# Completion signalling for the copies of the first tile's transposed rows out of PSUM

A Trainium2 kernel in raw Bass for eight cores, reviewed for correctness before it was run.

## The reference

~~~python
import numpy as np
import jax
import jax.numpy as jnp
def _softmax(x, axis=-1):
    return jax.nn.softmax(x, axis=axis)
def _gelu(x):
    return jax.nn.gelu(x, approximate=True)
def _silu(x):
    return jax.nn.silu(x)
def _sigmoid(x):
    return jax.nn.sigmoid(x)
def _layernorm(x, axis=-1, eps=1e-5):
    m = jnp.mean(x, axis=axis, keepdims=True)
    v = jnp.var(x, axis=axis, keepdims=True)
    return (x - m) / jnp.sqrt(v + eps)
def _scatter_add(tgt, idx, src, axis=0):
    return tgt.at[idx].add(src)
def _segment_sum(src, seg, n):
    return jax.ops.segment_sum(src, seg, n)
kernel_name = 'mk_seq_preln_d1_jaxref_1024_c8040d'
def setup_inputs(seed: int = 0):
    np.random.seed(seed)
    _w = jnp.asarray
    def _L0_attn_setup():
        import jax, jax.numpy as jnp
        import numpy as np
        HEAD = 8
        BLOCK = 64
        D_MODEL = 1024
        key = jax.random.key(seed)
        ks = jax.random.split(key, 9)
        d = D_MODEL
        s = 0.02
        return {'src': jax.random.normal(ks[0], (4, 4096, d), dtype=jnp.float32), 'Wq': jax.random.normal(ks[1], (d, d), dtype=jnp.float32) * s, 'bq': jax.random.normal(ks[2], (d,), dtype=jnp.float32) * s, 'Wk': jax.random.normal(ks[3], (d, d), dtype=jnp.float32) * s, 'bk': jax.random.normal(ks[4], (d,), dtype=jnp.float32) * s, 'Wv': jax.random.normal(ks[5], (d, d), dtype=jnp.float32) * s, 'bv': jax.random.normal(ks[6], (d,), dtype=jnp.float32) * s, 'Wo': jax.random.normal(ks[7], (d, d), dtype=jnp.float32) * s, 'bo': jax.random.normal(ks[8], (d,), dtype=jnp.float32) * s}
    _L0_attn_in = _L0_attn_setup()
    def _L0_ffn_setup():
        import jax, jax.numpy as jnp
        import numpy as np
        import math
        BETA = 0.9
        THRESHOLD = 1.0
        NUM_STEPS = 5
        ALPHA = 2.0
        @jax.custom_vjp
        def spike_fn(u):
            return (u > 0).astype(u.dtype)
        def _spike_fwd(u):
            return (spike_fn(u), u)
        def _spike_bwd(u, g):
            s = jnp.pi / 2.0 * ALPHA * u
            return (g * (ALPHA / 2.0) / (1.0 + s * s),)
        spike_fn.defvjp(_spike_fwd, _spike_bwd)
        key = jax.random.key(seed)
        k1, k2, k3 = jax.random.split(key, 3)
        n_embd = 1024
        x = jax.random.normal(k1, (4, 2048, n_embd), dtype=jnp.float32)
        W_fc = jax.random.normal(k2, (4 * n_embd, n_embd), dtype=jnp.float32) / math.sqrt(n_embd)
        W_proj = jax.random.normal(k3, (n_embd, 4 * n_embd), dtype=jnp.float32) / math.sqrt(4 * n_embd)
        return {'x': x, 'W_fc': W_fc, 'W_proj': W_proj}
    _L0_ffn_in = _L0_ffn_setup()
    _d = {
        "L0_attn_src": _L0_attn_in["src"],
        "L0_attn_Wq": _L0_attn_in["Wq"],
        "L0_attn_bq": _L0_attn_in["bq"],
        "L0_attn_Wk": _L0_attn_in["Wk"],
        "L0_attn_bk": _L0_attn_in["bk"],
        "L0_attn_Wv": _L0_attn_in["Wv"],
        "L0_attn_bv": _L0_attn_in["bv"],
        "L0_attn_Wo": _L0_attn_in["Wo"],
        "L0_attn_bo": _L0_attn_in["bo"],
        "L0_ffn_W_fc": _L0_ffn_in["W_fc"],
        "L0_ffn_W_proj": _L0_ffn_in["W_proj"],
    }
    _x0 = _d["L0_attn_src"]
    _d["L0_attn_src"] = jax.random.normal(jax.random.fold_in(jax.random.key(seed), 1), (8, 2048, 1024), dtype=_x0.dtype)
    del _x0
    return _d
def reference(L0_attn_src, L0_attn_Wq, L0_attn_bq, L0_attn_Wk, L0_attn_bk, L0_attn_Wv, L0_attn_bv, L0_attn_Wo, L0_attn_bo, L0_ffn_W_fc, L0_ffn_W_proj):
    def _L0_attn_ref(src, Wq, bq, Wk, bk, Wv, bv, Wo, bo):
        import jax, jax.numpy as jnp
        import numpy as np
        HEAD = 8
        BLOCK = 64
        D_MODEL = 1024
        B, S, D = src.shape
        H, bs = (HEAD, BLOCK)
        dk = D // H
        nb = S // bs
        q = (src @ Wq + bq).reshape(B, nb, bs, H, dk)
        k = (src @ Wk + bk).reshape(B, nb, bs, H, dk)
        v = (src @ Wv + bv).reshape(B, nb, bs, H, dk)
        scores = jnp.einsum('bnqhd,bnkhd->bhnqk', q, k) * dk ** (-0.5)
        probs = jax.nn.softmax(scores, axis=-1)
        out = jnp.einsum('bhnqk,bnkhd->bnqhd', probs, v).reshape(B, S, D)
        return out @ Wo + bo
    def _L0_ffn_ref(x, W_fc, W_proj):
        import jax, jax.numpy as jnp
        import numpy as np
        import math
        BETA = 0.9
        THRESHOLD = 1.0
        NUM_STEPS = 5
        ALPHA = 2.0
        @jax.custom_vjp
        def spike_fn(u):
            return (u > 0).astype(u.dtype)
        def _spike_fwd(u):
            return (spike_fn(u), u)
        def _spike_bwd(u, g):
            s = jnp.pi / 2.0 * ALPHA * u
            return (g * (ALPHA / 2.0) / (1.0 + s * s),)
        spike_fn.defvjp(_spike_fwd, _spike_bwd)
        h = jnp.square(jax.nn.relu(jnp.einsum('bsd,fd->bsf', x, W_fc)))
        y = jnp.einsum('bsf,df->bsd', h, W_proj)
        def step(mem, _):
            reset = jax.lax.stop_gradient(spike_fn(mem - THRESHOLD))
            mem_new = BETA * mem + y - reset * THRESHOLD
            spk = spike_fn(mem_new - THRESHOLD)
            return (mem_new, spk)
        mem0 = jnp.zeros_like(y)
        _, spks = jax.lax.scan(step, mem0, None, length=NUM_STEPS)
        return jnp.sum(spks, axis=0) / NUM_STEPS
    x = L0_attn_src
    x = x + _L0_attn_ref(_layernorm(x, axis=-1), L0_attn_Wq, L0_attn_bq, L0_attn_Wk, L0_attn_bk, L0_attn_Wv, L0_attn_bv, L0_attn_Wo, L0_attn_bo)
    x = x + _L0_ffn_ref(_layernorm(x, axis=-1), L0_ffn_W_fc, L0_ffn_W_proj)
    return x
~~~

## The kernel before

This version failed with a semaphore race:

~~~text
SemaphoreRace: PE (I-248) waits for semaphore $165 free_x >= 2, which can be met by Activation (I-5754) (incremented it to 2) and also by DVE (I-4541) (incremented it to 3): on hardware the wait may pass after either.
~~~

~~~python
from contextlib import ExitStack
import numpy as np
import concourse.bass as bass
import concourse.mybir as mybir
from concourse.bass_utils import run_bass_kernel_spmd
F32 = mybir.dt.float32
BF16 = mybir.dt.bfloat16
ALU = mybir.AluOpType
AX = mybir.AxisListType
ACT = mybir.ActivationFunctionType
T = 2048
D = 1024
F = 4096
DKS = float(128 ** (-0.5))
EPS = 1e-5
BETA = 0.9
THRESHOLD = 1.0
NUM_STEPS = 5
def spikes(y):
    f = np.float32
    mem, total = f(0.0), 0
    for _ in range(NUM_STEPS):
        reset = f(THRESHOLD) if mem - f(THRESHOLD) > 0 else f(0.0)
        mem = f(f(f(BETA) * mem) + y) - reset
        total += bool(mem - f(THRESHOLD) > 0)
    return total
def spike_levels():
    levels = []
    for k in range(1, NUM_STEPS + 1):
        lo, hi = np.float32(0.0), np.float32(4.0)
        while np.nextafter(lo, hi) < hi:
            mid = np.float32((np.float64(lo) + np.float64(hi)) / 2)
            if spikes(mid) >= k:
                hi = mid
            else:
                lo = mid
        levels.append(float(lo))
    return levels
def qk_keys(p, heads=range(8)):
    return [(kind, p, h) for h in heads for kind in "qk"]
def v_keys(p):
    return [("v", p, tt, half) for half in range(2) for tt in range(4)]
EARLY_UP = 21
def block_keys(b):
    if b == -1:
        return qk_keys(0)
    if b == 0:
        return qk_keys(1, range(4)) + v_keys(0) + qk_keys(1, range(4, 8)) + v_keys(1)
    if b < 3:
        return qk_keys(b + 1) + v_keys(b + 1)
    return [("up", 0, fc) for fc in range(EARLY_UP)]
BY_BLOCKS = (0, 3)
FIRST_SCORES = (-1, 10)
def scores_four(b, s):
    if (b, s) == FIRST_SCORES:
        return 0, 0
    return (b, s // 8) if b >= 0 and s in (0, 8) and (b, s) != (0, 0) else None
def softmax_pair(b, s):
    slots = [0, 4, 8, 12 if b == 0 else 11]
    return slots.index(s) if b >= 0 and s in slots else None
def turn_p_pair(b, s):
    slots = [2, 6, 10, 14 if b == 0 else 13] if b in BY_BLOCKS else [5, 9, 14, 17]
    return slots.index(s) if b >= 0 and s in slots else None
def values_four(b, s):
    slots = [16, 24] if b == 0 else [14 if b in BY_BLOCKS else 13, 18]
    return slots.index(s) if b >= 0 and s in slots else None
HALVED = 3
WARM, WARM_ASK, WARM_AGAIN = 30, 7, 6
def main_order():
    keys = []
    for b in range(-1, 4):
        keys += block_keys(b)
        if b >= 0:
            keys += [("o", b, tt, half) for tt in range(4) for half in range(2)]
    keys += [("up", 0, fc) for fc in range(EARLY_UP, 32)]
    for t in range(1, 4):
        keys += [("up", t, fc) for fc in range(32)]
    return {k: n for n, k in enumerate(keys)}
LN_STATS, LN_RSTD, LN_SCALE, LN_BLOCKS = 0, 1, 2, 3
EARLY_TURNS = (8, 11, 13, 15)
def ln_unit(b, s, step):
    if b == -1:
        return 4 + EARLY_TURNS.index(s - step + 3) if s - step + 3 in EARLY_TURNS else None
    first, apart = (13, 4) if b == 0 else (3, 4)
    n, rest = divmod(s - first - step, apart)
    return 4 * (b + 2) + n if b <= 2 and rest == 0 and 0 <= n < 4 else None
def ln_turn(b, s):
    return ln_unit(b, s, 3) if b == -1 else None
BY_DMA = 8
LAST = [(2, 0, 512), (2, 512, 512), (3, 0, 512), (3, 512, 256), (3, 768, 256)]
def turn_order():
    keys = [("x", 0)]
    for b in range(-1, 4):
        for s in range(len(block_keys(b))):
            if (i := ln_turn(b, s)) is not None:
                keys.append(("x", i))
            if b not in BY_BLOCKS and (j := turn_p_pair(b, s)) is not None:
                keys.append(("pt", b, j))
    return {k: n for n, k in enumerate(keys)}
def build_nc():
    nc = bass.Bass("TRN2", target_bir_lowering=False)
    x_h = nc.dram_tensor("x", [T, D], F32, kind="ExternalInput").ap()
    wq_h = nc.dram_tensor("Wq", [8, 128, 1024], F32, kind="ExternalInput").ap()
    wk_h = nc.dram_tensor("Wk", [8, 128, 1024], F32, kind="ExternalInput").ap()
    wv_h = nc.dram_tensor("Wv", [2, 128, 4096], F32, kind="ExternalInput").ap()
    wo_h = nc.dram_tensor("Wo", [128, 8192], F32, kind="ExternalInput").ap()
    bias_h = nc.dram_tensor("bqkv", [128, 24], F32, kind="ExternalInput").ap()
    bo_h = nc.dram_tensor("bo", [D], F32, kind="ExternalInput").ap()
    w1_h = nc.dram_tensor("Wfc", [8, 128, 4096], F32, kind="ExternalInput").ap()
    w2_h = nc.dram_tensor("Wpr", [8, 128, 4096], F32, kind="ExternalInput").ap()
    out_h = nc.dram_tensor("out", [T, D], F32, kind="ExternalOutput").ap()
    x2_h = nc.dram_tensor("x2", [T, D], F32, kind="Internal").ap()
    ctx = ExitStack()
    e = ctx.enter_context
    base = (nc.sbuf_base + 63) // 64 * 64
    def at(name, offset, cols, dtype):
        return nc.alloc_sbuf_tensor_at(name, [128, cols], dtype, offset=base + offset)
    W1A, WQ, WK, WV, WO = 0, 49152, 65536, 81920, 98304
    WORK = 114688
    wq_sb = at("wq_sb", WQ, 8192, BF16)
    wk_sb = at("wk_sb", WK, 8192, BF16)
    wv_sb = at("wv_sb", WV, 8192, BF16)
    wo_sb = at("wo_sb", WO, 8192, BF16)
    xnt = [at(f"xnt_{i}", WORK + 8192 * i, 4096, BF16) for i in range(2)]
    q_sb = at("q_sb", WORK + 16384, 4096, BF16)
    k_sb = at("k_sb", WORK + 24576, 4096, BF16)
    V_AT, ATTN_AT = WORK + 32768, WORK + 40960
    v_sb = at("v_sb", V_AT, 4096, BF16)
    attn_sb = at("attn_sb", ATTN_AT, 4096, BF16)
    p_sb = [at(f"p_sb_{i}", WORK + 57344 + 1024 * i, 512, BF16) for i in range(2)]
    pt_sb = [at(f"pt_sb_{i}", WORK + a, 512, BF16) for i, a in enumerate([59392, 60416, 58368, 96256])]
    bo_sb = at("bo_sb", WORK + 61440, 1024, F32)
    h_sb = [at(f"h_sb_{i}", WORK + 1024 * i, 512, BF16) for i in range(32)]
    xn2t = at("xn2t", WORK + 49152, 4096, BF16)
    blk = [at("blk_0", W1A + 32768, 4096, BF16), at("blk_1", WORK, 4096, BF16),
           at("blk_2", WORK + 57344, 4096, BF16)]
    w1_at = [W1A + 8192 * i for i in range(6)] + [WQ, WQ + 8192]
    w2_at = [WK, WK + 8192, WV, WV + 8192, V_AT, ATTN_AT, WO, WO + 8192]
    w1_sb = [at(f"w1_sb_{i}", a, 4096, BF16) for i, a in enumerate(w1_at)]
    w2_sb = [at(f"w2_sb_{i}", a, 4096, BF16) for i, a in enumerate(w2_at)]
    xs = [at(f"xs_{i}", W1A + 32768 + 4096 * i, 1024, F32) for i in range(4)]
    xl = [at(f"xl_{i}", WORK + 65536 + 4096 * i, 1024, F32) for i in range(2)]
    xr = [at(f"xr_{i}", WORK + 73728 + 4096 * i, 1024, F32) for i in range(4)]
    xn = [at(f"xn_{i}", WORK + 90112 + 2048 * i, 1024, BF16) for i in range(2)]
    e_sb = at("e_sb", WORK + 94208, 512, F32)
    acc_sb = at("acc_sb", WORK + 94208, 1024, BF16)
    SMALL = WORK + 97280
    ident = at("ident", SMALL, 128, BF16)
    bias_sb = at("bias_sb", SMALL + 256, 24, F32)
    bqs_sb = at("bqs_sb", SMALL + 352, 8, F32)
    eps_sb = at("eps_sb", SMALL + 384, 1, F32)
    stat = [at(f"stat_{i}", SMALL + 416 + 64 * i, 12, F32) for i in range(2)]
    mv = [at(f"mv_{i}", SMALL + 544 + 32 * i, 2, F32) for i in range(2)]
    lnv = [at(f"lnv_{i}", SMALL + 608 + 32 * i, 1, F32) for i in range(2)]
    rstd = [at(f"rstd_{i}", SMALL + 672 + 32 * i, 1, F32) for i in range(2)]
    nmax = at("nmax", SMALL + 736, 8, F32)
    ssum = at("ssum", SMALL + 768, 8, F32)
    rsum = at("rsum", SMALL + 800, 8, F32)
    table_sb = at("table_sb", SMALL + 832, 1, F32)
    ps_m = [e(nc.psum_tensor(f"ps_m{i}", [128, 512], F32)) for i in range(3)]
    ps_t = e(nc.psum_tensor("ps_t", [128, 1024], BF16))
    ps_y = [e(nc.psum_tensor(f"ps_y{i}", [128, 1024], F32)) for i in range(2)]
    ps_s = ps_y[0]
    ps_v = ps_y[1]
    ps_x = [None] + [y.bitcast(BF16) for y in (ps_y[0][:, 512:1024], ps_v[:, 0:512], ps_v[:, 512:1024])]
    def sem(name):
        return e(nc.semaphore(name))
    ld_xr = [sem(f"ld_xr{i}") for i in range(4)]
    ld_xs = [sem(f"ld_xs{i}") for i in range(4)]
    ld_xl = [sem(f"ld_xl{i}") for i in range(2)]
    ld_bias, ld_bo, ld_wo = sem("ld_bias"), sem("ld_bo"), sem("ld_wo")
    ld_wq = [sem(f"ld_wq{i}") for i in range(8)]
    ld_wk = [sem(f"ld_wk{i}") for i in range(8)]
    ld_wv = [sem(f"ld_wv{i}") for i in range(2)]
    ld_w1 = [sem(f"ld_w1{i}") for i in range(8)]
    ld_w2 = [sem(f"ld_w2{i}") for i in range(8)]
    st_x2 = [sem(f"st_x2{i}") for i in range(4)]
    st_out = [sem(f"st_out{i}") for i in range(4)]
    st_last = sem("st_last")
    full_m = [sem(f"full_m{i}") for i in range(3)]
    free_m = [sem(f"free_m{i}") for i in range(3)]
    full_t, free_t = sem("full_t"), sem("free_t")
    full_x, free_x = sem("full_x"), sem("free_x")
    ve_blk = sem("ve_blk")
    ld_turn = [sem(f"ld_turn{i}") for i in range(2)]
    full_s, free_s = sem("full_s"), sem("free_s")
    full_v, free_v = sem("full_v"), sem("free_v")
    full_y, free_y = sem("full_y"), sem("free_y")
    ac_ln, ac_rstd, ac_exp = sem("ac_ln"), sem("ac_rstd"), sem("ac_exp")
    ve_var, ve_xn, ve_p, ve_sq = sem("ve_var"), sem("ve_xn"), sem("ve_p"), sem("ve_sq")
    ve_pt = sem("ve_pt")
    ve_bqs, ve_eps, ve_out = sem("ve_bqs"), sem("ve_eps"), sem("ve_out")
    ve_c = sem("ve_c")
    gp_id, ve_zero, pe_warm = sem("gp_id"), sem("ve_zero"), sem("pe_warm")
    main_no = main_order()
    turn_no = turn_order()
    levels = spike_levels()
    def bank(key):
        return ps_m[main_no[key] % 3]
    def filled(key):
        return full_m[main_no[key] % 3], main_no[key] // 3 + 1
    def emptied(key):
        return free_m[main_no[key] % 3], main_no[key] // 3 + 1
    def p_buffer(p, j):
        return p_sb[0 if p in BY_BLOCKS else j % 2]
    def pt_buffer(p, j):
        return pt_sb[j if p in BY_BLOCKS else j % 2]
    def p_turned(p, j):
        if p in BY_BLOCKS:
            return ve_pt, 4 * BY_BLOCKS.index(p) + j + 1
        return free_t, turn_no[("pt", p, j)] + 1
    def scores_at(p, bl):
        return (bl % 2, bl // 2) if p in BY_BLOCKS else (bl // 4, bl % 4)
    def values_bank(h):
        return ps_v if h % 4 < 2 else ps_s
    def last_bank(piece):
        tt, first, n = piece
        return ps_m[0][:, 0:n] if piece == LAST[-1] else ps_y[tt % 2][:, first:first + n]
    def ln_source(i):
        if i < 4:
            return xr[i], (ld_xr[i], 16)
        if i < 8:
            return xs[i - 4], (ld_xs[i - 4], 16)
        return xl[i % 2], (ld_xl[i % 2], 64 * ((i - 8) // 2 + 1))
    def turned(i):
        return (full_x, i) if 1 <= i <= 3 else (full_t, turn_no[("x", i)] + 1)
    def turned_copied(i):
        return (free_x, i) if 1 <= i <= 3 else (free_t, turn_no[("x", i)] + 1)
    def turn_bank(i):
        return ps_x[i] if 1 <= i <= 3 else ps_t[:]
    def ln_tile(n):
        return xnt[n % 2] if n < 4 else xn2t
    def tokens(turned_tile, c, first, n):
        return turned_tile[:].rearrange("p (i c t) -> p i c t", i=4, c=8)[:, first:first + n, c, :]
    def tile_turned(n):
        if n < 2:
            return turned_copied(4 * n + 3)
        return ld_turn[n % 2], 256 * (n // 2)
    def blocks_of(n):
        return blk[0 if n < 4 else 1 if n == 4 else 2]
    def tensor_program(E):
        def turn_free(key):
            if turn_no[key] > 0:
                E.wait_ge(free_t, turn_no[key])
        def turn_x(i):
            E.wait_ge(ve_xn, i + 1)
            if i == 0:
                E.wait_ge(gp_id, 2)
            if i == 0 or i > 3:
                turn_free(("x", i))
            for c in range(8):
                m = E.transpose(turn_bank(i)[:, c * 128:(c + 1) * 128],
                                xn[i % 2][:, c * 128:(c + 1) * 128], ident[:])
            m.then_inc(turned(i)[0], 1)
        def main_free(key):
            if main_no[key] >= 3:
                E.wait_ge(free_m[main_no[key] % 3], main_no[key] // 3)
        def q_or_k(key):
            kind, p, h = key
            w_sb, loaded = (wq_sb, ld_wq) if kind == "q" else (wk_sb, ld_wk)
            if h == 0 and kind == "q":
                E.wait_ge(*tile_turned(p))
            if p == 0:
                E.wait_ge(loaded[h], 16)
            main_free(key)
            for c in range(8):
                k0 = h * 1024 + c * 128
                m = E.matmul(bank(key)[:], w_sb[:, k0:k0 + 128], tokens(xnt[p % 2], c, 0, 4),
                             start=(c == 0), stop=(c == 7))
            m.then_inc(filled(key)[0], 1)
        def q_or_k_half(key, half):
            kind, _, h = key
            w_sb, loaded = (wq_sb, ld_wq) if kind == "q" else (wk_sb, ld_wk)
            if half == 0:
                E.wait_ge(loaded[h], 16)
            if key == ("q", 0, 0):
                E.wait_ge(*turned_copied(2 * half))
                E.wait_ge(*turned_copied(2 * half + 1))
            for c in range(8):
                k0 = h * 1024 + c * 128
                m = E.matmul(bank(key)[:, half * 256:(half + 1) * 256], w_sb[:, k0:k0 + 128],
                             tokens(xnt[0], c, 2 * half, 2), start=(c == 0), stop=(c == 7))
            return m
        def v_group(key):
            _, p, tt, half = key
            if p == 0:
                E.wait_ge(ld_wv[half], 16)
            main_free(key)
            for c in range(8):
                k0 = half * 4096 + c * 512
                m = E.matmul(bank(key)[:],
                             xnt[p % 2][:, tt * 1024 + c * 128:tt * 1024 + (c + 1) * 128],
                             wv_sb[:, k0:k0 + 512], start=(c == 0), stop=(c == 7))
            m.then_inc(filled(key)[0], 1)
        def o_group(key):
            _, p, tt, half = key
            if tt == 0 and half == 0:
                E.wait_ge(free_v, 8 * p + 8)
                if p == 0:
                    E.wait_ge(ld_wo, 16 * 8)
            main_free(key)
            for h in range(8):
                k0 = h * 1024 + half * 512
                m = E.matmul(bank(key)[:], attn_sb[:, h * 512 + tt * 128:h * 512 + (tt + 1) * 128],
                             wo_sb[:, k0:k0 + 512], start=(h == 0), stop=(h == 7))
            m.then_inc(filled(key)[0], 1)
        def up_group(key):
            _, t, fc = key
            if fc == 0:
                E.wait_ge(*tile_turned(4 + t))
            if t == 0 and fc % 4 == 0:
                E.wait_ge(ld_w1[fc // 4], 16 * 4)
            main_free(key)
            for c in range(8):
                k0 = (fc % 4) * 1024 + c * 128
                m = E.matmul(bank(key)[:], w1_sb[fc // 4][:, k0:k0 + 128],
                             tokens(xn2t, c, 0, 4),
                             start=(c == 0), stop=(c == 7))
            m.then_inc(filled(key)[0], 1)
        def main(key):
            if key[0] in "qk":
                q_or_k(key)
            elif key[0] == "v":
                v_group(key)
            elif key[0] == "o":
                o_group(key)
            else:
                up_group(key)
        def scores(p, f):
            if f == 0 and p > 0:
                E.wait_ge(free_v, 8 * p)
            if p + f > 0:
                E.wait_ge(free_s, 4 * p + 2 * f)
            for h in range(4 * f, 4 * f + 4):
                E.wait_ge(*emptied(("q", p, h)))
                E.wait_ge(*emptied(("k", p, h)))
                for bl in sorted(range(8), key=lambda bl: scores_at(p, bl)):
                    half, col = scores_at(p, bl)
                    s0 = (h % 4) * 256 + col * 64
                    m = E.matmul(
                        ps_s[half * 64:half * 64 + 64, s0:s0 + 64],
                        q_sb[:, h * 512 + bl * 64:h * 512 + (bl + 1) * 64],
                        k_sb[:, h * 512 + bl * 64:h * 512 + (bl + 1) * 64],
                        start=True, stop=True)
                if h % 2 == 1:
                    m.then_inc(full_s, 1)
        def turn_p(p, j):
            E.wait_ge(ve_p, 4 * p + j + 1)
            turn_free(("pt", p, j))
            for i in range(4):
                m = E.transpose(ps_t[:, i * 128:(i + 1) * 128],
                                p_buffer(p, j)[:, i * 128:(i + 1) * 128], ident[:])
            m.then_inc(full_t, 1)
        def values(p, f):
            E.wait_ge(*p_turned(p, 2 * f + 1))
            E.wait_ge(*emptied(("v", p, 3, f)))
            if p + f > 0:
                E.wait_ge(free_v, 8 * p + 4 * f)
            E.wait_ge(free_s, 4 * p + 4)
            for h in range(4 * f, 4 * f + 4):
                for bl in range(8):
                    kb = (bl % 2) * 64
                    pt = pt_buffer(p, h // 2)[kb:kb + 64, :]
                    if p in BY_BLOCKS:
                        probs = pt.rearrange("p (b g t) -> p g b t", b=2, g=8)[:, (h % 2) * 4 + bl // 2, :, :]
                    else:
                        p0 = (h % 2) * 256 + (bl % 4) // 2 * 128 + (bl // 4) * 64
                        probs = pt[:, p0:p0 + 64]
                    o0 = (bl % 2) * 512 + (h % 2) * 256 + (bl // 2) * 64
                    v0 = (bl // 2) * 1024 + h * 128
                    m = E.matmul(values_bank(h)[:, o0:o0 + 64], v_sb[kb:kb + 64, v0:v0 + 128],
                                 probs, start=True, stop=True)
                if h % 2 == 1:
                    m.then_inc(full_v, 1)
        def y_free(t, tt):
            n = 4 * t + tt
            if n < 2:
                E.wait_ge(free_v, 32)
            else:
                E.wait_ge(free_y, n - 1)
        def down_step(out, t, tt, fc, first, n):
            if tt == 0 and first == 0:
                E.wait_ge(ve_sq, 32 * t + fc + 1)
                if t == 0 and fc % 4 == 0:
                    E.wait_ge(ld_w2[fc // 4], 16 * 4 if fc < 16 else 16)
            k0 = (fc % 4) * 1024 + first
            return E.matmul(out,
                            h_sb[fc][:, tt * 128:(tt + 1) * 128],
                            w2_sb[fc // 4][:, k0:k0 + n], start=(fc == 0), stop=(fc == 31))
        E.wait_ge(ve_zero, 1)
        for i in range(WARM):
            m = E.matmul(ps_m[2][:], attn_sb[:, 0:128], attn_sb[:, 0:512], start=True, stop=True)
            if i == WARM_ASK:
                m.then_inc(pe_warm, 1)
        turn_x(0)
        turn_x(1)
        for _ in range(WARM_AGAIN):
            E.matmul(ps_m[2][:], attn_sb[:, 0:128], attn_sb[:, 0:512], start=True, stop=True)
        for s, key in enumerate(block_keys(-1)[:HALVED]):
            q_or_k_half(key, 0)
            if s == 1:
                turn_x(2)
                turn_x(3)
        for b in range(-1, 4):
            for s, key in enumerate(block_keys(b)):
                if (i := ln_turn(b, s)) is not None:
                    turn_x(i)
                if b not in BY_BLOCKS and (j := turn_p_pair(b, s)) is not None:
                    turn_p(b, j)
                if (which := scores_four(b, s)) is not None:
                    scores(*which)
                if (f := values_four(b, s)) is not None:
                    values(b, f)
                if b == -1 and s < HALVED:
                    q_or_k_half(key, 1).then_inc(filled(key)[0], 1)
                else:
                    main(key)
            if b >= 0:
                for tt in range(4):
                    for half in range(2):
                        main(("o", b, tt, half))
        for fc in range(EARLY_UP, 32):
            main(("up", 0, fc))
        for t in range(4):
            if t > 0:
                for fc in range(32):
                    main(("up", t, fc))
            for tt in range(4):
                y_free(t, tt)
                if t == 3 and tt >= 2:
                    for piece in (piece for piece in LAST if piece[0] == tt):
                        if piece == LAST[-1]:
                            E.wait_ge(free_m[0], sum(n % 3 == 0 for n in main_no.values()))
                        for fc in range(32):
                            m = down_step(last_bank(piece), t, tt, fc, *piece[1:])
                        m.then_inc(full_y, 1)
                    continue
                for fc in range(32):
                    for half in range(2):
                        m = down_step(ps_y[tt % 2][:, half * 512:(half + 1) * 512],
                                      t, tt, fc, half * 512, 512)
                m.then_inc(full_y, 1)
    def scalar_program(E):
        def ln_rstd(i):
            E.wait_ge(ve_var, i + 1)
            E.activation(lnv[i % 2][:], mv[i % 2][:, 1:2], ACT.Ln,
                         bias=eps_sb[:, 0:1]).then_inc(ac_ln, 1)
            E.wait_ge(ac_ln, i + 1)
            E.activation(rstd[i % 2][:], lnv[i % 2][:], ACT.Exp, scale=-0.5).then_inc(ac_rstd, 1)
        def turn_copy(i):
            E.wait_ge(*turned(i))
            E.copy(ln_tile(i // 4)[:, i % 4 * 1024:(i % 4 + 1) * 1024],
                   turn_bank(i)).then_inc(turned_copied(i)[0], 1)
        def main(key):
            E.wait_ge(*filled(key))
            if key[0] == "q":
                h = key[2]
                if key == ("q", 0, 0):
                    E.wait_ge(ve_bqs, 1)
                    E.wait_ge(ld_bias, 16)
                m = E.activation(q_sb[:, h * 512:(h + 1) * 512], bank(key)[:], ACT.Identity,
                                 bias=bqs_sb[:, h:h + 1], scale=DKS)
            elif key[0] == "k":
                h = key[2]
                m = E.activation(k_sb[:, h * 512:(h + 1) * 512], bank(key)[:], ACT.Identity,
                                 bias=bias_sb[:, 8 + h:9 + h])
            elif key[0] == "v":
                v0 = key[2] * 1024 + key[3] * 512
                m = E.copy(v_sb[:, v0:v0 + 512], bank(key)[:])
            else:
                m = E.activation(h_sb[key[2]][:], bank(key)[:], ACT.Relu)
            m.then_inc(emptied(key)[0], 1)
        def exps(p, j):
            E.wait_ge(free_s, 4 * p + j + 1)
            E.activation(e_sb[:], e_sb[:], ACT.Exp).then_inc(ac_exp, 1)
        def store_x2(p, tt):
            for half in range(2):
                E.wait_ge(*emptied(("o", p, tt, half)))
            j = 4 * p + tt
            E.dma_start(out=x2_h[j * 128:(j + 1) * 128, :], in_=xr[tt][:]).then_inc(st_x2[tt], 16)
        def value_copy(p, h):
            E.wait_ge(full_v, 4 * p + h // 2 + 1)
            src = bass.AP(values_bank(h)[:].tensor, (h % 2) * 256,
                          [[1024, 128], [512, 2], [64, 4], [1, 64]])
            dst = bass.AP(attn_sb[:].tensor, h * 512, [[4096, 128], [64, 2], [128, 4], [1, 64]])
            E.activation(dst, src, ACT.Identity,
                         bias=bias_sb[:, 16 + h:17 + h]).then_inc(free_v, 1)
        E.dma_start(out=bias_sb[:], in_=bias_h).then_inc(ld_bias, 16)
        E.wait_ge(ve_eps, 1)
        E.activation(table_sb[:], eps_sb[:], ACT.Ln)
        ln_rstd(0)
        ln_rstd(1)
        turn_copy(0)
        turn_copy(1)
        ln_rstd(2)
        ln_rstd(3)
        turn_copy(2)
        for b in range(-1, 4):
            for s, key in enumerate(block_keys(b)):
                if (i := ln_turn(b, s)) is not None:
                    turn_copy(i)
                if (f := values_four(b, s)) is not None:
                    value_copy(b, 4 * f)
                    value_copy(b, 4 * f + 1)
                if (i := ln_unit(b, s, LN_RSTD)) is not None:
                    ln_rstd(i)
                if b < 1 or key[0] != "v":
                    main(key)
                if f is not None:
                    value_copy(b, 4 * f + 2)
                    value_copy(b, 4 * f + 3)
                if (j := softmax_pair(b, s)) is not None:
                    exps(b, j)
            if b >= 0:
                for tt in range(4):
                    store_x2(b, tt)
        for fc in range(EARLY_UP, 32):
            main(("up", 0, fc))
        for t in range(4):
            if t > 0:
                for fc in range(32):
                    main(("up", t, fc))
            if t < 3:
                i = 20 + 4 * t
                for j in range(4):
                    ln_rstd(i + j)
    def vector_program(E):
        steps = 0
        def chained(instruction):
            nonlocal steps
            steps += 1
            instruction.then_inc(ve_c, 1)
            return steps
        def ln_stats(i):
            src, loaded = ln_source(i)
            E.wait_ge(*loaded)
            chained(E.bn_stats(stat[i % 2][:, 0:6], src[:, 0:512]))
            n = chained(E.bn_stats(stat[i % 2][:, 6:12], src[:, 512:1024]))
            E.wait_ge(ve_c, n)
            E.bn_aggr(mv[i % 2][:], stat[i % 2][:]).then_inc(ve_var, 1)
        def ln_scale(i):
            src, _ = ln_source(i)
            E.wait_ge(ac_rstd, i + 1)
            if 2 <= i < BY_DMA + 2:
                E.wait_ge(*turned(i - 2))
            elif i >= BY_DMA + 2:
                E.wait_ge(ve_blk, i - 2 - BY_DMA + 1)
            E.tensor_scalar(xn[i % 2][:], src[:], mv[i % 2][:, 0:1], rstd[i % 2][:, 0:1],
                            ALU.subtract, ALU.mult).then_inc(ve_xn, 1)
        def ln_blocks(i):
            n, u = divmod(i, 4)
            if u == 0 and n in (3, 6, 7):
                E.wait_ge(*tile_turned(n - 1))
            E.wait_ge(ve_xn, i + 1)
            dst = blocks_of(n)[:].rearrange("p (a c u t) -> p c a u t", a=4, c=8, u=4)
            E.transpose(dst[:, :, :, u, :],
                        xn[i % 2][:].rearrange("p (c a t) -> p c a t", c=8, a=4)).then_inc(ve_blk, 1)
        def softmax_shift(p, j):
            s8 = ps_s[:, j % 2 * 512:(j % 2 + 1) * 512].rearrange("p (g k) -> p g k", g=8)
            E.wait_ge(full_s, 4 * p + j + 1)
            c = chained(E.tensor_reduce(nmax[:], s8, AX.X, ALU.max, negate=True))
            E.wait_ge(ve_c, c)
            E.tensor_tensor(e_sb[:].rearrange("p (g k) -> p g k", g=8), s8,
                            nmax[:].unsqueeze(2).broadcast_to([128, 8, 64]),
                            ALU.add).then_inc(free_s, 1)
        def softmax_scale(p, j):
            e8 = e_sb[:].rearrange("p (g k) -> p g k", g=8)
            E.wait_ge(ac_exp, 4 * p + j + 1)
            c = chained(E.tensor_reduce(ssum[:], e8, AX.X, ALU.add))
            E.wait_ge(ve_c, c)
            c = chained(E.reciprocal(rsum[:], ssum[:]))
            E.wait_ge(ve_c, c)
            if p in BY_BLOCKS and j > 0:
                E.wait_ge(*p_turned(p, j - 1))
            if p == 1 and j == 1:
                E.wait_ge(full_v, 4)
            E.tensor_tensor(p_buffer(p, j)[:].rearrange("p (g k) -> p g k", g=8), e8,
                            rsum[:].unsqueeze(2).broadcast_to([128, 8, 64]),
                            ALU.mult).then_inc(ve_p, 1)
        def p_turn(p, j):
            blocks = p_buffer(p, j)[:].rearrange("p (g b t) -> p g b t", g=8, b=2)
            turned = pt_buffer(p, j)[:].rearrange("p (b g t) -> p g b t", b=2, g=8)
            if p > 0:
                E.wait_ge(full_v, 4 * p)
            E.wait_ge(ve_p, 4 * p + j + 1)
            c = chained(E.transpose(turned, blocks))
            E.wait_ge(ve_c, c)
            for r in range(4):
                half, to = r % 2, r // 2 * 2 + 1 - r % 2
                m = E.transpose(turned[32 * to:32 * to + 32, :, half, :],
                                blocks[32 * r:32 * r + 32, :, 1 - half, :])
            m.then_inc(ve_pt, 1)
        def p_copy(p, j):
            E.wait_ge(full_t, turn_no[("pt", p, j)] + 1)
            E.tensor_copy(pt_buffer(p, j)[:], ps_t[:, 0:512]).then_inc(free_t, 1)
        def v_copy(key):
            _, p, tt, half = key
            E.wait_ge(*filled(key))
            v0 = tt * 1024 + half * 512
            E.tensor_copy(v_sb[:, v0:v0 + 512], bank(key)[:]).then_inc(emptied(key)[0], 1)
        def add_bo(p, tt):
            E.wait_ge(ld_xr[tt], 16 * (p + 1))
            if p == 0 and tt == 0:
                E.wait_ge(ld_bo, 16)
            return chained(E.tensor_tensor(xr[tt][:], xr[tt][:], bo_sb[:], ALU.add))
        def o_add(p, tt, added):
            E.wait_ge(ve_c, added)
            for half in range(2):
                key = ("o", p, tt, half)
                hs = slice(half * 512, (half + 1) * 512)
                E.wait_ge(*filled(key))
                E.tensor_tensor(xr[tt][:, hs], bank(key)[:], xr[tt][:, hs],
                                ALU.add).then_inc(emptied(key)[0], 1)
        def square(t, fc):
            E.wait_ge(*emptied(("up", t, fc)))
            E.tensor_tensor(h_sb[fc][:], h_sb[fc][:], h_sb[fc][:], ALU.mult).then_inc(ve_sq, 1)
        def spike_count(y, acc, x, before, last):
            if before > 0:
                E.wait_ge(ve_out, before)
            c = chained(E.tensor_single_scalar(acc, y, levels[0], ALU.is_gt))
            for level in levels[1:]:
                E.wait_ge(ve_c, c)
                m = E.scalar_tensor_tensor(acc, y, level, acc, ALU.is_gt, ALU.add)
                if level != levels[-1]:
                    c = chained(m)
            m.then_inc(free_y, 1)
            E.wait_ge(free_y, last)
            E.scalar_tensor_tensor(x, acc, 1.0 / NUM_STEPS, x, ALU.mult,
                                   ALU.add).then_inc(ve_out, 1)
        def outputs(t, tt):
            n = 4 * t + tt
            E.wait_ge(full_y, n + 1)
            E.wait_ge(ld_xr[tt], 16 * (5 + t))
            spike_count(ps_y[tt % 2][:], acc_sb[:], xr[tt][:], n, n + 1)
        E.memset(eps_sb[:], EPS).then_inc(ve_eps, 1)
        E.memset(attn_sb[:, 0:512], 0.0).then_inc(ve_zero, 1)
        ln_stats(0)
        ln_stats(1)
        ln_scale(0)
        ln_scale(1)
        ln_stats(2)
        ln_stats(3)
        ln_scale(2)
        ln_scale(3)
        E.wait_ge(*turned(3))
        E.tensor_copy(ln_tile(0)[:, 3 * 1024:4 * 1024], turn_bank(3)).then_inc(turned_copied(3)[0], 1)
        E.wait_ge(ld_bias, 16)
        E.tensor_single_scalar(bqs_sb[:], bias_sb[:, 0:8], DKS, ALU.mult).then_inc(ve_bqs, 1)
        for b in range(-1, 4):
            keys = block_keys(b)
            added = {}
            for s, key in enumerate(keys):
                if (j := softmax_pair(b, s)) is not None:
                    softmax_shift(b, j)
                if (j := turn_p_pair(b, s)) is not None:
                    if b in BY_BLOCKS:
                        p_turn(b, j)
                    else:
                        p_copy(b, j)
                if (i := ln_unit(b, s, LN_SCALE)) is not None:
                    ln_scale(i)
                if b >= 0 and (i := ln_unit(b, s, LN_BLOCKS)) is not None:
                    ln_blocks(i)
                if (i := ln_unit(b, s, LN_STATS)) is not None:
                    ln_stats(i)
                if s > 0 and (j := softmax_pair(b, s - 1)) is not None:
                    softmax_scale(b, j)
                if b > 0 and key[0] == "v":
                    v_copy(key)
                if b == 3 and s > 0:
                    square(0, s - 1)
                if b >= 0 and s >= len(keys) - 4:
                    tt = s - (len(keys) - 4)
                    added[tt] = add_bo(b, tt)
            if b == 3:
                square(0, EARLY_UP - 1)
            if b >= 0:
                for tt in range(4):
                    o_add(b, tt, added[tt])
        for fc in range(EARLY_UP, 32):
            square(0, fc)
        for t in range(4):
            if t > 0:
                outputs(t - 1, 3)
                for fc in range(32):
                    square(t, fc)
            if t < 3:
                i = 20 + 4 * t
                ln_stats(i)
                ln_stats(i + 1)
                for j in (i, i + 1):
                    ln_scale(j)
                    ln_blocks(j)
                ln_stats(i + 2)
                outputs(t, 0)
                ln_scale(i + 2)
                ln_blocks(i + 2)
                ln_stats(i + 3)
                ln_scale(i + 3)
                ln_blocks(i + 3)
            else:
                outputs(t, 0)
            outputs(t, 1)
            if t < 3:
                outputs(t, 2)
        for n, (tt, first, cols) in enumerate(LAST):
            cs = slice(first, first + cols)
            E.wait_ge(full_y, 15 + n)
            E.wait_ge(ld_xr[tt], 16 * 8)
            spike_count(last_bank((tt, first, cols)), acc_sb[:, cs], xr[tt][:, cs],
                        max(14, 13 + n if n < 4 else 16), 15 + n)
    def gpsimd_program(E):
        def w_load(dst, src, done):
            E.dma_start(out=dst, in_=src).then_inc(done, 16)
        def store_out(t, tt):
            j = 4 * t + tt
            E.wait_ge(ve_out, j + 1)
            E.dma_start(out=out_h[j * 128:(j + 1) * 128, :], in_=xr[tt][:]).then_inc(st_out[tt], 16)
        def w_pieces(dst, src, done):
            for j in range(src.shape[1] // 1024):
                w_load(dst[:, j * 1024:(j + 1) * 1024], src[:, j * 1024:(j + 1) * 1024], done)
        def w1_load(i):
            w_pieces(w1_sb[i], w1_h[i], ld_w1[i])
        def w2_load(i):
            if i < 4:
                w_pieces(w2_sb[i], w2_h[i], ld_w2[i])
            else:
                w_load(w2_sb[i][:], w2_h[i], ld_w2[i])
        E.iota(ident[:], [[1, 128]], base=0, channel_multiplier=-1,
               allow_small_or_imprecise_dtypes=True).then_inc(gp_id, 1)
        E.wait_ge(gp_id, 1)
        E.tensor_single_scalar(ident[:], ident[:], 0.0, ALU.is_equal).then_inc(gp_id, 1)
        E.wait_ge(pe_warm, 1)
        for h in range(8):
            hs = slice(h * 1024, (h + 1) * 1024)
            if h >= 2:
                E.wait_ge(ld_wq[h - 2], 16)
            w_load(wq_sb[:, hs], wq_h[h], ld_wq[h])
            if h >= 2:
                E.wait_ge(ld_wk[h - 2], 16)
            w_load(wk_sb[:, hs], wk_h[h], ld_wk[h])
        for half in range(2):
            E.wait_ge(ld_wk[6 + half], 16)
            w_load(wv_sb[:, half * 4096:(half + 1) * 4096], wv_h[half], ld_wv[half])
        E.wait_ge(*filled(("v", 0, 0, 0)))
        w_pieces(wo_sb, wo_h, ld_wo)
        E.wait_ge(*filled(("q", 1, 4)))
        w1_load(0)
        E.wait_ge(*filled(("v", 1, 0, 0)))
        w1_load(1)
        E.wait_ge(*filled(("q", 2, 0)))
        w1_load(5)
        E.wait_ge(*filled(("q", 2, 4)))
        w1_load(2)
        E.wait_ge(*filled(("v", 2, 0, 0)))
        w1_load(3)
        E.wait_ge(*tile_turned(3))
        w1_load(4)
        E.wait_ge(*filled(("q", 3, 7)))
        w1_load(6)
        w1_load(7)
        E.wait_ge(*filled(("k", 3, 7)))
        w2_load(0)
        w2_load(1)
        E.wait_ge(*filled(("v", 3, 3, 1)))
        w2_load(2)
        w2_load(3)
        E.wait_ge(full_v, 16)
        w2_load(4)
        E.wait_ge(*filled(("o", 3, 3, 1)))
        w2_load(5)
        w2_load(6)
        w2_load(7)
        for t in range(3):
            for tt in range(4):
                store_out(t, tt)
    def sync_program(E):
        def rows(src, j):
            return src[j * 128:(j + 1) * 128, :]
        def xl_load(i):
            n, u = divmod(i, 4)
            if i >= 10:
                E.wait_ge(ve_xn, i - 1)
            src = (x_h if n < 4 else x2_h)[n % 4 * 512:(n % 4 + 1) * 512, :]
            if n >= 4:
                for tt in range(4):
                    E.wait_ge(st_x2[tt], 16 * (n - 3))
            for g in range(4):
                r = 128 * g + 32 * u
                E.dma_start(out=xl[i % 2][32 * g:32 * g + 32, :],
                            in_=src[r:r + 32, :]).then_inc(ld_xl[i % 2], 16)
        def xr_load(k, tt):
            src = rows(x_h, 4 * k + tt) if k < 4 else rows(x2_h, 4 * (k - 4) + tt)
            if 0 < k < 5:
                E.wait_ge(st_x2[tt], 16 * k)
            elif k > 4:
                E.wait_ge(st_out[tt], 16 * (k - 4))
            E.dma_start(out=xr[tt][:], in_=src).then_inc(ld_xr[tt], 16)
        def turn_tile(n):
            E.wait_ge(ve_blk, 4 * n + 4 - BY_DMA)
            if n < 4:
                E.wait_ge(*filled(("v", n - 2, 3, 1)))
            elif n > 4:
                E.wait_ge(*filled(("up", n - 5, 31)))
            dst = ln_tile(n)
            for i in range(4):
                for a in range(4):
                    E.dma_start(out=dst[32 * a:32 * a + 32, i * 1024:(i + 1) * 1024],
                                in_=blocks_of(n)[32 * i:32 * i + 32, a * 1024:(a + 1) * 1024]
                                ).then_inc(ld_turn[n % 2], 16)
        for tt in range(4):
            xr_load(0, tt)
        for i in range(4):
            E.wait_ge(ld_wk[i + 1], 16)
            E.dma_start(out=xs[i][:], in_=rows(x_h, 4 + i)).then_inc(ld_xs[i], 16)
        E.wait_ge(ld_wv[1], 16)
        E.dma_start(out=bo_sb[:], in_=bass.AP(bo_h.tensor, 0, [[0, 128], [1, 1024]])).then_inc(ld_bo, 16)
        xl_load(8)
        xl_load(9)
        for b in range(3):
            for i in (4 * b + 10, 4 * b + 11):
                xl_load(i)
            if b > 0:
                for tt in range(4):
                    xr_load(b, tt)
            for i in (4 * b + 12, 4 * b + 13):
                xl_load(i)
            turn_tile(b + 2)
        for tt in range(4):
            xr_load(3, tt)
        xl_load(22)
        xr_load(4, 0)
        E.wait_ge(ld_w2[7], 16)
        for tt in range(1, 4):
            xr_load(4, tt)
        xl_load(23)
        turn_tile(5)
        for t in range(1, 4):
            if t < 3:
                for i in (4 * t + 20, 4 * t + 21):
                    xl_load(i)
            for tt in range(4):
                xr_load(4 + t, tt)
            if t < 3:
                for i in (4 * t + 22, 4 * t + 23):
                    xl_load(i)
                turn_tile(5 + t)
        for tt in range(2):
            E.wait_ge(ve_out, 13 + tt)
            E.dma_start(out=rows(out_h, 12 + tt), in_=xr[tt][:]).then_inc(st_last, 16)
        for n, (tt, first, cols) in enumerate(LAST):
            cs = slice(first, first + cols)
            E.wait_ge(ve_out, 15 + n)
            E.dma_start(out=rows(out_h, 12 + tt)[:, cs], in_=xr[tt][:, cs]).then_inc(st_last, 16)
        for tt in range(4):
            E.wait_ge(st_out[tt], 16 * 3)
        E.wait_ge(st_last, 16 * 7)
    with nc.Block() as block:
        @block.tensor
        def _(E):
            tensor_program(E)
        @block.vector
        def _(E):
            vector_program(E)
        @block.scalar
        def _(E):
            scalar_program(E)
        @block.gpsimd
        def _(E):
            gpsimd_program(E)
        @block.sync
        def _(E):
            sync_program(E)
    ctx.close()
    return nc
_NC_CACHE = None
def get_nc():
    global _NC_CACHE
    if _NC_CACHE is None:
        _NC_CACHE = build_nc()
    return _NC_CACHE
def kernel(L0_attn_src, L0_attn_Wq, L0_attn_bq, L0_attn_Wk, L0_attn_bk,
           L0_attn_Wv, L0_attn_bv, L0_attn_Wo, L0_attn_bo,
           L0_ffn_W_fc, L0_ffn_W_proj):
    nc = get_nc()
    def f32(a):
        return np.asarray(a, dtype=np.float32)
    def whole(a):
        return np.ascontiguousarray(a)
    x = f32(L0_attn_src)
    def by_head(w):
        return whole(f32(w).reshape(8, 128, 8, 128).transpose(2, 1, 0, 3).reshape(8, 128, 1024))
    wv = f32(L0_attn_Wv).reshape(8, 128, 2, 512).transpose(2, 1, 0, 3).reshape(2, 128, 4096)
    wo = f32(L0_attn_Wo).reshape(8, 128, 1024).transpose(1, 0, 2).reshape(128, 8192)
    bias = np.stack([f32(b).reshape(8, 128) for b in (L0_attn_bq, L0_attn_bk, L0_attn_bv)])
    w1 = f32(L0_ffn_W_fc).reshape(8, 4, 128, 8, 128).transpose(0, 4, 1, 3, 2).reshape(8, 128, 4096)
    w2 = f32(L0_ffn_W_proj).reshape(1024, 8, 4, 128).transpose(1, 3, 2, 0).reshape(8, 128, 4096)
    common = {
        "Wq": by_head(L0_attn_Wq),
        "Wk": by_head(L0_attn_Wk),
        "Wv": whole(wv),
        "Wo": whole(wo),
        "bqkv": whole(bias.transpose(2, 0, 1).reshape(128, 24)),
        "bo": whole(f32(L0_attn_bo)),
        "Wfc": whole(w1),
        "Wpr": whole(w2),
    }
    in_maps = [dict(common, x=whole(x[c])) for c in range(8)]
    res = run_bass_kernel_spmd(nc, in_maps, core_ids=list(range(8)))
    return np.stack([res.results[c]["out"] for c in range(8)], axis=0)
~~~

## The change

The first four row groups of the layer-normed input are transposed on the tensor engine into separate PSUM banks and copied to SBUF by two engines: the scalar engine takes groups 0 to 2, the vector engine group 3. The change gives the vector engine's copy its own semaphore, `ve_x3`, so that `free_x` counts only the scalar engine's copies of groups 1 and 2. `turned_copied(i)` remains the single place that names the semaphore and count for each group, so the signalling and waiting sides both follow it.

~~~diff
--- before.py
+++ after.py
@@ -187,9 +187,9 @@
     full_v, free_v = sem("full_v"), sem("free_v")
     full_y, free_y = sem("full_y"), sem("free_y")
     ac_ln, ac_rstd, ac_exp = sem("ac_ln"), sem("ac_rstd"), sem("ac_exp")
     ve_var, ve_xn, ve_p, ve_sq = sem("ve_var"), sem("ve_xn"), sem("ve_p"), sem("ve_sq")
-    ve_pt = sem("ve_pt")
+    ve_pt, ve_x3 = sem("ve_pt"), sem("ve_x3")
     ve_bqs, ve_eps, ve_out = sem("ve_bqs"), sem("ve_eps"), sem("ve_out")
     ve_c = sem("ve_c")
     gp_id, ve_zero, pe_warm = sem("gp_id"), sem("ve_zero"), sem("pe_warm")
     main_no = main_order()
@@ -224,9 +224,11 @@
         return xl[i % 2], (ld_xl[i % 2], 64 * ((i - 8) // 2 + 1))
     def turned(i):
         return (full_x, i) if 1 <= i <= 3 else (full_t, turn_no[("x", i)] + 1)
     def turned_copied(i):
-        return (free_x, i) if 1 <= i <= 3 else (free_t, turn_no[("x", i)] + 1)
+        if i == 3:
+            return ve_x3, 1
+        return (free_x, i) if 1 <= i <= 2 else (free_t, turn_no[("x", i)] + 1)
     def turn_bank(i):
         return ps_x[i] if 1 <= i <= 3 else ps_t[:]
     def ln_tile(n):
         return xnt[n % 2] if n < 4 else xn2t
~~~

## The check

The check is the build for the chip, then a run in the instruction-level simulator with its race detector on. The run must end, and the outputs must be finite and agree with the reference within bounds. The ways it can end:

A. it passes
B. a data race: two accesses to the same memory (SBUF, PSUM or DRAM) that nothing orders, a PSUM bank conflict among them
C. a semaphore race: a wait that different increments can meet, or an increment or clear that is not ordered with a wait and can change what the wait sees
D. deadlock or hang: instructions wait on each other for ever, whether the build finds the cycle, the simulator stops, or the run times out
E. NaN or inf turns up in an output or on the way
F. wrong values: finite, but they differ from the reference by more than the check allows
G. a read of memory that was never written or still holds another tile's data, or an access out of bounds
H. the build refuses the kernel: no space, an operand or instruction that the hardware rules do not allow, or a check of the builder such as low-precision accumulation
I. the chip stops the program with an error

## The review, before the run

**The changed semaphores.** Before the change, `free_x` was raised by ACT for groups 1 and 2 and by DVE for group 3, and nothing ordered the last two. Now `turned_copied(3)` is `(ve_x3, 1)`.
- ACT's `turn_copy(1)` and `turn_copy(2)` take `free_x` to 1 and 2. No other instruction raises it.
- DVE's `tensor_copy` of `turn_bank(3)` uses `turned_copied(3)[0]`, so it raises `ve_x3` once.
- PE waits in `q_or_k_half` for `("q", 0, 0)`. Half 0 waits `free_t >= 1` and `free_x >= 1`; half 1 waits `free_x >= 2` and `ve_x3 >= 1`. Every count is reached by exactly one engine.
- `tile_turned(0)` would also return `ve_x3`, but `q_or_k` never sees `("q", 0, 0)`, because the first three keys go through the halves.
- About 91 semaphores are allocated. `free_x` was $165 and roughly the 66th, so one more stays below 256.

**Other semaphores raised by two engines.** Only `free_t` and `free_m` remain.
- `free_t`: ACT copies x0 and x4..x7 (counts 1 to 5), then DVE's `p_copy` makes 6 to 13. `turn_free` makes PE wait for count n before transpose n, so each increment follows the previous one.
- `free_m`: ACT and DVE both empty main banks. `main_free` makes key n wait for key n-3, so increments on one bank form a chain. Keys 0 to 2 need no wait.

**PSUM reuse.** `ps_x[1]` is the second bank of `ps_s`; `ps_x[2]` and `ps_x[3]` are the two banks of `ps_v`.
- `scores(0, 0)` at `(-1, 10)` overwrites `ps_s`, after PE has waited `free_x >= 1`.
- `values(0, 0)` overwrites `ps_v`, after PE has waited `free_x >= 2` and `ve_x3 >= 1`. That second wait orders DVE's read before the overwrite.
- While ACT reads `ps_x[2]`, PE is in `ps_x[3]` or in `ps_m`; while DVE reads `ps_x[3]`, PE is in `ps_m`. All are distinct banks.

**Half-bank groups.** Half 1 begins with `start=(c == 0)` in the bank that holds finished half 0. The Trainium skill's PSUM page says this clears written-bits over the bank but leaves the data. Half 0 accumulates no more, so its sums stand.

**Deadlock at the start.** DVE's group-3 copy needs `full_x >= 3`. PE reaches that after two half groups, which need `free_t` and `free_x` at 1 and the first weights. ACT gives both before `ln_rstd(2)`, which feeds `ln_scale(2)` and `turn_x(2)`. ACT's first `main` needs half 1 and `ve_bqs`, and DVE issues the latter after its copy. There is no cycle.

**SBUF reuse.**
- `xn[i % 2]`: scales 2 to 5 wait `full_t` 1 and `full_x` 1, 2, 3, all raised by PE alone.
- `xnt[0]`: ACT writes columns 0..3071 and DVE 3072..4095. Half 0 reads only groups 0 and 1.
- `blk_0` over `xs`: written at block 0 step 16 or later, after DVE has read the `xs` tiles.
- `h_sb[16..20]` over `q_sb`: ACT writes from step 16 of block 3; the last scores are issued at step 8.
- `pt_sb[2]` over `p_sb[1]`: guarded by `E.wait_ge(full_v, 4)` and, for tile 3, by `full_v >= 12`.

**Layouts.** The four patch transposes in `p_turn` fill the off-diagonal 32x32 blocks: source quadrant r, column half 1-r%2, to its partner quadrant. That matches the `values` view. The non-block path indexes consistently too.

**Counts at the end.** `full_y` and `free_y` reach 14, then 15..19 over `LAST`. `st_last` gets seven increments against `16 * 7`.

**Numerics.** The operands and arithmetic are untouched. bf16 rounding near the spike levels is the residual risk.

**Least trusted place:** the early overlay of `ps_x` on `ps_s` and `ps_v`. Its safety now rests on two separate PE waits, and the earlier run gives no evidence that the program was checked past it.

A 86%, B 4%, C 4%, D 1%, E 0.5%, F 2.5%, G 1%, H 0.5%, I 0.5%

Forecast: A

## The result

The version passed the check.

## Why

**What the two runs decide.** The earlier version failed on one named wait: PE waits for `free_x >= 2`, which ACT could meet by raising it to 2 and DVE by raising it to 3. The two versions differ only in the completion signal of group 3, and the second passed. The shared `free_x` was therefore the fault reported, and giving group 3 its own semaphore removes it.

**Why the old count was ambiguous.** ACT copies groups 1 and 2 and DVE copies group 3. Both wait on `full_x`, which only PE raises, but nothing orders ACT's copy of group 2 against DVE's copy of group 3. Once `free_x` stood at 1, either copy could bring it to 2, so PE could pass that wait with group 2 still in PSUM. In the old code PE's next wait, for `free_x >= 3`, came before the half-1 matmuls and needed all three copies, so the reported fault is an ambiguous wait; no wrong data was shown.

**Why the new counts hold.** `turned_copied(3)` returns `return ve_x3, 1`, and groups 1 and 2 return `(free_x, i)`. ACT alone raises `free_x`, in program order, to 1 and 2. DVE alone raises `ve_x3`, once. In `q_or_k_half`, half 0 of `("q", 0, 0)` waits for `free_t >= 1` and `free_x >= 1`. Half 1 waits for `free_x >= 2` and `ve_x3 >= 1`. Each value now stands for definite copies.

**Both ends follow one helper.** DVE signals with `.then_inc(turned_copied(3)[0], 1)` and PE waits with `E.wait_ge(*turned_copied(2 * half + 1))`.
- Had DVE's line named `free_x` by hand, nothing would raise `ve_x3`. In PE's code the half-1 wait comes before the matmuls that raise `filled(("q", 0, 0))`. In ACT's code `main(("q", 0, 0))` comes after `turn_copy(2)` and waits for that signal. The check would first report PE's wait for `free_x >= 2`, ambiguous again as in the printed message; on a chip PE would stop for ever at the wait for `ve_x3` and ACT behind it (not run).
- Had PE's wait for group 3 been dropped, half 1 could read columns 3072 to 4095 of `xnt[0]` while DVE was still writing them: a data race (not run).

**PSUM overlays.** `ps_x[1]` is the second bank of `ps_s`; `ps_x[2]` and `ps_x[3]` are the banks of `ps_v`. PE overwrites them with `scores(0, 0)` at step 10 of block -1 and with `values(0, 0)` in block 0. It issues both after the waits above, so the copies out have finished by then.

**Semaphores that two engines still raise.** `free_t` and `free_m` keep this form, and the detector accepts them. PE's `turn_free` waits for count n before transpose n. `main_free` makes each key from the fourth on wait until the key three places earlier has been emptied. Each increment thus follows the previous one. `free_x` had no such chain: PE transposes groups 2 and 3 with no wait for a copy between them.

**Buffers and start-up.** For groups 2 to 9, `xn[i % 2]` is rewritten only after `turned(i - 2)`, which PE alone raises; later groups wait for `ve_blk` instead. The start has no cycle: PE reaches `turn_x(2)` after half groups that need, besides the first weights, only groups 0 and 1, which ACT copies before `ln_rstd(2)`.

**What is not settled.** The pass shows no margin to the check's bounds and nothing about speed. No run leaves out a single wait, so the claim that each is needed rests on reading the code.

## On a chip

The kernel compares `y` with fixed spike levels, so a small difference in the arithmetic can move an output by one step of 1/5. The Trainium skill's page on ScalarE activation tables says the chip evaluates such functions as piecewise cubics from a table and that exp ships with an error bound of 400 ulp; whether the simulator reproduces that error is not shown. No chip run is shown, so agreement there stays open.

## The review in hindsight

The forecast was right. The deciding step was to name every engine that raises each changed semaphore: "ACT's `turn_copy(1)` and `turn_copy(2)` take `free_x` to 1 and 2. No other instruction raises it." It then matched those values with PE's waits in both halves of `("q", 0, 0)`.

The second useful step was to look for the same shape elsewhere. The review found that `free_t` and `free_m` are still raised by two engines and showed that `turn_free` and `main_free` chain their increments. That separated a safe shared counter from the one that had failed.

It also noticed that `tile_turned(0)` would return the new semaphore, and showed that `q_or_k` never receives that key. The start-up order was followed through all three engines, which closed the deadlock that a new semaphore can bring. The pass shows no real flaw in these steps.

## What to carry to other kernels

When two engines raise one counting semaphore, check that each increment is ordered after the one before it; otherwise a wait for a middle value does not say whose work is done. Giving each compute engine its own semaphore, as here, or chaining the increments through the producer, as `turn_free` and `main_free` do, makes such a wait definite. After splitting a semaphore, list every raiser and every waiter of both halves again, and check that all of them take the name and the count from the same place.
